# A change to a kernel

A Trainium2 kernel in raw Bass. Each change is traced through the code before it is run; then its result is given, and at the end why.

## The inputs

The reference program's inputs, by name, type and shape:

~~~text
x: float32 [8, 256, 128]
ctx_1024: float32 [8, 64, 128]
mask_SxS2_if1: int32 [256, 64]
mask_BxS2_bk0: bool [8, 64]
L0_xattn_w_sim: float32 [384]
L0_xattn_b_sim: float32 [1]
L0_xattn_W_qv: float32 [512, 128]
L0_xattn_b_qv: float32 [128]
L0_ffn_gate_w: float32 [128, 8]
L0_ffn_gate_b: float32 [8]
L0_ffn_w1: float32 [8, 128, 512]
L0_ffn_b1: float32 [8, 512]
L0_ffn_w2: float32 [8, 512, 128]
L0_ffn_b2: float32 [8, 128]
L1_xattn_Wq: float32 [128, 128]
L1_xattn_bq: float32 [128]
L1_xattn_Wk: float32 [128, 128]
L1_xattn_bk: float32 [128]
L1_xattn_Wv: float32 [128, 128]
L1_xattn_bv: float32 [128]
L1_xattn_Wo: float32 [128, 128]
L1_xattn_bo: float32 [128]
L1_ffn_bn_gamma: float32 [128]
L1_ffn_bn_beta: float32 [128]
L1_ffn_w_q: float32 [2048, 128]
L1_ffn_keys_p: float32 [8, 32, 2, 128]
L1_ffn_down: float32 [8192, 128]
L1_ffn_up: float32 [8192, 128]
L2_xattn_q_w: float32 [128, 128]
L2_xattn_q_b: float32 [128]
L2_xattn_kv_w: float32 [128, 256]
L2_xattn_kv_b: float32 [256]
L2_xattn_proj_w: float32 [128, 128]
L2_xattn_proj_b: float32 [128]
L2_ffn_router_w0: float32 [128, 32]
L2_ffn_wg0: float32 [32, 128, 64]
L2_ffn_wu0: float32 [32, 128, 64]
L2_ffn_wd0: float32 [32, 64, 128]
L2_ffn_router_w1: float32 [128, 32]
L2_ffn_wg1: float32 [32, 128, 64]
L2_ffn_wu1: float32 [32, 128, 64]
L2_ffn_wd1: float32 [32, 64, 128]
L3_xattn_Wq: float32 [128, 1024]
L3_xattn_bq: float32 [1024]
L3_xattn_Wk: float32 [128, 1024]
L3_xattn_bk: float32 [1024]
L3_xattn_Wv: float32 [128, 1024]
L3_xattn_bv: float32 [1024]
L3_xattn_Wo: float32 [1024, 128]
L3_xattn_bo: float32 [128]
L3_xattn_ln_gamma: float32 [128]
L3_xattn_ln_beta: float32 [128]
L3_ffn_gate_w: float32 [64, 128]
L3_ffn_gate_bias: float32 [64]
L3_ffn_We_gate: float32 [64, 128, 64]
L3_ffn_We_up: float32 [64, 128, 64]
L3_ffn_We_down: float32 [64, 64, 128]
L3_ffn_Ws_gate: float32 [128, 64]
L3_ffn_Ws_up: float32 [128, 64]
L3_ffn_Ws_down: float32 [64, 128]
~~~

## The kernel

This version passes the check below. Parts that the changes do not touch are left out, as marked.

~~~python
from contextlib import ExitStack
import concourse.bass as bass
from concourse import mybir
F32 = mybir.dt.float32
F32R = mybir.dt.float32r
BF16 = mybir.dt.bfloat16
I32 = mybir.dt.int32
U32 = mybir.dt.uint32
U8 = mybir.dt.uint8
ALU = mybir.AluOpType
ACT = mybir.ActivationFunctionType
AX = mybir.AxisListType
P = 128
D = 128
B, S, C = 8, 256, 64
T = B * S
NT = T // P
BLK = 512
NB = T // BLK
TPB = BLK // P
H = 16
HC = H * C
# ... lines 23 to 25 left out
E0, F0, K0 = 8, 512, 4
E2, E3, FH = 32, 64, 64
PAIRS = 16
NH, NK = 8, 32
NE = NK * NK
G3, GE, TG = 8, 8, 4
class Tally:
    def __init__(self, eng, sem):
        self.eng, self.sem, self.n = eng, sem, 0
# ... lines 35 to 48 left out
def known(n, least):
    return not isinstance(n, int) or n >= least
# ... lines 51 to 64 left out
COLS = {}
ROWS = {}
def _place(table, names):
    at = 0
    for name, width in names:
# ... lines 70 to 76 left out
class Core:
    def __init__(self, nc, ctx, dram):
        self.nc, self.ctx, self.dram = nc, ctx, dram
        self.own_sems, self.last_sems = [], []
        self.offset = {}
        def sb(name, shape, dt=F32):
            self.offset[name] = nc.sbuf_base
            return ctx.enter_context(nc.sbuf_tensor(name, shape, dt))
        self.X = sb("X", [P, NT, D])
        self.XN = sb("XN", [P, NT, D])
        self.XT = sb("XT", [P, T])
        self.RA = sb("RA", [P, 12288])
        self.RB = sb("RB", [P, 16384])
        self.RC = sb("RC", [P, 8448])
        self.RW = sb("RW", [P, 4096])
        self.identf = sb("identf", [P, P])
        self.identb = sb("identb", [P, P], BF16)
        self.pair_sel = sb("pair_sel", [PARTS * E2, PAIRS, P], BF16)
        self.one_sel = sb("one_sel", [PARTS * E0, E0, P], BF16)
        self.head16 = sb("head16", [P, H])
        self.head2 = sb("head2", [P, 2])
        self.iota = sb("iota", [P, E2])
        self.before = sb("before", [P, G3 * G3])
        self.gates = sb("gates", [P, 2 * E2 + E3])
        self.eps = sb("eps", [P, 1])
        self.cols = sb("cols", [P, NCOLS])
        self.rows = sb("rows", [P, NROWS])
        self.ctxT = sb("ctxT", [P, B * C])
        self.stats = sb("stats", [P, NT, 6])
        self.mom = sb("mom", [P, 8, NT])
        self.region = {"RA": self.RA, "RB": self.RB, "RC": self.RC, "XT": self.XT}
        self.PS = ctx.enter_context(nc.psum_tensor("PS", [P, 8, BLK], F32))
        self.PB = self.PS[:].bitcast(BF16)
    def rounded(self, name, region, at, width, partitions=P):
        return self.nc.alloc_sbuf_tensor_at(name, [partitions, width], F32R, offset=self.offset[region] + 4 * at)[:]
    def sem(self, name):
        self.own_sems.append(self.nc.alloc_semaphore(name=name))
        return self.own_sems[-1]
    def lasting_sem(self, name):
        return self.ctx.enter_context(self.nc.semaphore(name))
# ... lines 117 to 120 left out
    def col(self, name, k=0):
        at, _ = COLS[name]
        return self.cols[:, at + k:at + k + 1]
    def row(self, name):
        at, width = ROWS[name]
        return self.rows[:, at:at + width]
def over(ap, axis, n):
    ap = ap.unsqueeze(axis)
    shape = list(ap.shape)
    shape[axis] = n
    return ap.broadcast_to(shape)
class Norm:
    def __init__(self, k, name, src, turn=True, counted=False):
        self.k, self.src, self.turn = k, src, turn
        self.counted = counted
        self.var_ready = k.sem(f"{name}_var_ready")
        self.std_ready = k.sem(f"{name}_std_ready")
        self.xn_ready = k.sem(f"{name}_xn_ready")
        self.xt_turned = k.sem(f"{name}_xt_turned")
        self.xt_ready = k.sem(f"{name}_xt_ready")
# ... lines 141 to 145 left out
def norm_vector(dve, k, nm, own, loaded=None):
    st, mom = k.stats, k.mom
# ... lines 148 to 162 left out
    for t in range(NT):
        dve.tensor_scalar(k.XN[:, t, :], nm.src[:, t, :], mean[:, t:t + 1], rstd[:, t:t + 1],
                          ALU.subtract, ALU.mult).then_inc(nm.xn_ready, 1)
def norm_scalar(act, k, nm, first=None):
    act.wait_ge(nm.var_ready, 1)
    act.activation(k.mom[:, 6, :], k.mom[:, 4, :], ACT.Sqrt, bias=k.eps[:, 0:1],
                   scale=1.0 / D).then_inc(nm.std_ready, 1)
    if nm.turn:
        if first:
            first()
        for b in range(NB):
            act.wait_ge(nm.xt_turned, b + 1)
            act.activation(k.XT[:, bass.ts(b, BLK)], k.PS[:, b, :], ACT.Copy).then_inc(nm.xt_ready, 1)
def norm_tensor(pe, k, nm, behind=None):
    for t in range(NT):
        pe.wait_ge(nm.xn_ready, t + 1)
        mm = pe.transpose(k.PS[:, t // TPB, bass.ts(t % TPB, P)], k.XN[:, t, :], k.identf[:])
# ... lines 180 to 185 left out
def setup(k):
    nc, dram = k.nc, k.dram
    k.made, k.zeroed = k.lasting_sem("constants_made"), k.lasting_sem("zeroed")
    k.x_loaded = [k.lasting_sem(f"x_loaded{q}") for q in range(NB)]
    k.small_loaded, k.ctx_loaded = k.lasting_sem("small_loaded"), k.lasting_sem("ctx_loaded")
    k.l0x_loaded, k.l0f_loaded = k.lasting_sem("l0x_loaded"), k.lasting_sem("l0f_loaded")
    k.att_loaded, k.keys_loaded = k.lasting_sem("att_loaded"), k.lasting_sem("keys_loaded")
    k.l2f_loaded, k.l3x_loaded = k.lasting_sem("l2f_loaded"), k.lasting_sem("l3x_loaded")
    k.l3f_loaded, k.l3d_loaded = k.lasting_sem("l3f_loaded"), k.lasting_sem("l3d_loaded")
# ... lines 195 to 207 left out
    with nc.Block() as block:
        @block.sync
        def _(sp):
# ... lines 211 to 214 left out
        def _(pool):
# ... lines 216 to 219 left out
def loads(sp, k):
# ... lines 221 to 223 left out
    sp.dma_start(k.rows[:], dram["rows"].broadcast_to([P, NROWS])).then_inc(k.small_loaded, 16)
# ... lines 225 to 228 left out
    sp.dma_start(k.W1_0, dram["w1_0"]).then_inc(k.l0f_loaded, 16)
    sp.dma_start(k.W2_0, dram["w2_0"]).then_inc(k.l0f_loaded, 16)
    sp.dma_start(k.b2_0, dram["b2_0"]).then_inc(k.l0f_loaded, 16)
    sp.dma_start(k.gw0, dram["gw0"]).then_inc(k.l0f_loaded, 16)
# ... lines 233 to 237 left out
    sp.dma_start(k.RC[:, 0:2048], dram["w_q"]).then_inc(k.keys_loaded, 16)
    sp.dma_start(k.RC[:, 2048:2560], dram["keysT"]).then_inc(k.keys_loaded, 16)
    sp.dma_start(k.RC[:, 2560:3584], dram["downT"]).then_inc(k.keys_loaded, 16)
    sp.dma_start(k.RC[:, 3584:4608], dram["up"]).then_inc(k.keys_loaded, 16)
def fills(dve, k):
# ... lines 243 to 245 left out
    dve.memset(k.pair_sel[:], 0.0).then_inc(k.zeroed, 1)
    dve.memset(k.one_sel[:], 0.0).then_inc(k.zeroed, 1)
def additive_masks(dve, k):
    dve.wait_ge(k.att_loaded, 64)
    dve.tensor_scalar(k.mask1_add, k.mask1, 0, FAR, ALU.is_equal, ALU.mult).then_inc(k.masks_made, 1)
    dve.tensor_scalar(k.mask2_add, k.mask2, 0, FAR, ALU.not_equal, ALU.mult).then_inc(k.masks_made, 1)
def constants(pool, k, own):
# ... lines 253 to 255 left out
    own.settle(pool.affine_select(out=k.identb[:], in_=k.identb[:], compare_op=ALU.not_equal, fill=1.0, base=0,
                                  pattern=[[-1, P]], channel_multiplier=1))
    pool.wait_ge(k.zeroed, 5)
    own.settle(pool.affine_select(out=k.head16[:], in_=k.head16[:], compare_op=ALU.is_ge, fill=0.0, base=0,
                                  pattern=[[-(P // H), H]], channel_multiplier=1))
    own.settle(pool.affine_select(out=k.head16[:], in_=k.head16[:], compare_op=ALU.is_ge, fill=0.0,
                                  base=P // H - 1, pattern=[[P // H, H]], channel_multiplier=-1))
# ... lines 263 to 265 left out
    own.settle(pool.affine_select(out=k.before[:], in_=k.before[:], compare_op=ALU.is_gt, fill=0.0, base=0,
                                  pattern=[[1, G3], [-1, G3]], channel_multiplier=0))
    for part in range(PARTS):
        own.settle(pool.affine_select(out=k.pair_sel[:], in_=k.pair_sel[:], compare_op=ALU.not_equal,
                                      fill=1.0, base=-part * E2, pattern=[[-2, PAIRS], [-1, 2], [0, FH]],
                                      channel_multiplier=1))
        own.settle(pool.affine_select(out=k.one_sel[:], in_=k.one_sel[:], compare_op=ALU.not_equal,
                                      fill=1.0, base=-part * E0, pattern=[[-1, E0], [0, P]],
                                      channel_multiplier=1))
# ... lines 275 to 283 stand in the diff
    a_ready, at_turned, at_ready = k.sem("l0x_a_ready"), k.sem("l0x_at_turned"), k.sem("l0x_at_ready")
    mt_ready, bshift, bexp = k.sem("l0x_mt_ready"), k.sem("l0x_bshift"), k.sem("l0x_bexp")
    batt_ready, bc_turned, bc_ready = k.sem("l0x_batt_ready"), k.sem("l0x_bc_turned"), k.sem("l0x_bc_ready")
# ... lines 287 to 289 left out
    R = RB[:, 1536:2048]
    w2b = RB[:, 2048:2176]
    sim = RB[:, 2304:3328].rearrange("p (t c) -> p t c", t=NT)
# ... lines 293 to 306 left out
    SIM, MT, BC, HC = 4, 6, 6, 7
    sim_ps = PS[:, SIM:SIM + 2, :].rearrange("p a (t c) -> p (a t) c", c=C)
    q2 = qmax.rearrange("p (b j) -> p j b", j=2)
    with nc.Block() as block:
        @block.sync
        def _(sp):
            loads(sp, k)
        @block.gpsimd
        def _(pool):
            k.clear_last(pool)
            own = Tally(pool, gps)
            constants(pool, k, own)
# ... lines 319 to 325 stand in the diff
            fills(dve, k)
            norm_vector(dve, k, nm, own, loaded=k.x_loaded)
            own.mark(dve.memset(ones, 1.0))
            dve.wait_ge(k.ctx_loaded, 16)
            dve.wait_ge(k.small_loaded, 64)
            own.settle(dve.tensor_scalar(R, k.ctxT[:], k.col("w_sim", 2), k.col("w_sim", 0), ALU.mult, ALU.add))
            dve.tensor_scalar(w2b, ones, k.col("w_sim", 1), None, ALU.mult).then_inc(w_ready, 1)
# ... lines 333 to 336 left out
            dve.tensor_tensor(sim, sim, over(qmax, 2, C), ALU.subtract).then_inc(shifted, 1)
            dve.wait_ge(mt_ready, 1)
            own.settle(dve.tensor_reduce(bmax, PS[0:B, MT, 0:S], AX.X, ALU.max))
            dve.tensor_scalar(batt, PS[0:B, MT, 0:S], bmax, None, ALU.subtract).then_inc(bshift, 1)
            dve.wait_ge(exped, 1)
            own.settle(dve.tensor_reduce(qsum, sim, AX.X, ALU.add))
            own.settle(dve.reciprocal(qrec, qsum))
            dve.tensor_tensor(sim, sim, over(qrec, 2, C), ALU.mult).then_inc(a_ready, 1)
# ... lines 345 to 352 stand in the diff
            own.settle(dve.tensor_copy(hc, PS[:, HC, 0:B]))
            dve.wait_ge(k.l0x_loaded, 32)
            for b in range(B):
                ins = dve.scalar_tensor_tensor(w14[:, b, :], k.Wqv[:, 3, :], hc[:, b:b + 1], k.Wqv[:, 0, :],
                                               ALU.mult, ALU.add)
            ins.then_inc(w14_ready, 1)
            for q in range(NB):
                dve.wait_ge(hq_done, q + 1)
                dve.tensor_tensor(F3[:, bass.ts(q, BLK)], k.XT[:, bass.ts(q, BLK)], PS[:, q, :],
                                  ALU.mult).then_inc(f3_ready, 1)
# ... lines 363 to 375 left out
        def _(act):
# ... lines 377 to 382 left out
            for q in range(NB):
                act.activation(AT[:, bass.ts(q, BLK)], PS[0:C, q, :], ACT.Copy).then_inc(at_ready, 1)
            for q in range(NB):
# ... lines 386 to 392 stand in the diff
            pe.wait_ge(w_ready, 1)
            pe.wait_ge(nm.xt_ready, NB)
            for t in range(NT):
                b = t // 2
                pe.matmul(sim_ps[:, t, :], k.XT[:, bass.ts(t, P)], R[:, bass.ts(b, C)], start=True, stop=False)
# ... lines 398 to 418 left out
            for b in range(B):
                pe.wait_ge(at_ready, NB)
# ... lines 421 to 425 left out
            pe.wait_ge(hq_ready, NB)
            for t in range(NT):
                o = PS[:, 4 + t // TPB, bass.ts(t % TPB, P)]
                pe.matmul(o, k.XT[:, bass.ts(t, P)], w14[:, t // 2, :], start=True, stop=False)
                pe.matmul(o, HQ[:, bass.ts(t, P)], k.Wqv[:, 1, :], start=False, stop=False)
                mm = pe.matmul(o, F3[:, bass.ts(t, P)], k.Wqv[:, 2, :], start=False, stop=True)
                if t % TPB == TPB - 1:
                    mm.then_inc(out_done, 1)
class Step:
# ... lines 435 to 482 stand in the diff
        self.out_added = k.sem(f"{name}_out_added")
# ... lines 484 to 501 stand in the diff
            self.no.append(n)
# ... lines 503 to 517 stand in the diff
            return j * self.K + (0 if odd else c - 1)
        return None
    def slot_user(self, j, c):
        if 4 <= c < self.even:
            return j * self.K + c - 3
        if known(j, 1):
            return j * self.K - self.K + (self.even - 3 + c if c < 4 else c + 1)
        return None
# ... lines 526 to 531 left out
    def blocks(self, eng, block):
        for g, steps in enumerate(self.passes):
            before = self.passes[max(g - 1, 0)]
            block(g * NB, 0, g, steps, before)
            with eng.Fori(1, NB) as i:
                block(i + g * NB, i, g, steps, steps)
def wait_user(eng, sem, count):
    if count is not None:
        eng.wait_ge(sem, count)
# ... lines 541 to 570 stand in the diff
                n = e.no[c]
                sel, group = st.spread
                wait_user(pe, e.weighted, e.spread_user(j, n))
                if e.spread_user(j, n) is not None and sel.shape[0] <= 32:
                    pe.sem_inc(e.paced, 1)
                pe.matmul(PS[:, e.SPREAD + n % 2, :], sel, r.WT[:, group, bass.ts(i, BLK)], start=True,
                          stop=True).then_inc(e.spread_ready, 1)
            if c >= e.lag:
                if c == e.lag and known(j, 1):
                    pe.wait_ge(e.acc_read, j)
                if c == e.lag and extra is not None:
                    pe.sem_inc(e.paced, 1)
                    extra(pe, i)
                down(j, c - e.lag, steps[c - e.lag])
            elif known(j, 1):
                down(j - 1, K - e.lag + c, before[K - e.lag + c])
            if c == e.lag + 1 and known(j, 1):
                turn()
    e.blocks(pe, block)
    last = len(e.passes) * NB - 1
    for c in range(K - e.lag, K):
        down(last, c, e.passes[-1][c])
    pe.wait_ge(e.acc_read, last + 1)
    turn()
def experts_scalar(act, e):
    PS, K = e.k.PS, e.K
    def copy_sum(blocks):
        act.wait_ge(e.down_done, blocks * K)
        act.activation(e.OT, PS[:, e.ACC, :], ACT.Copy).then_inc(e.acc_read, 1)
    def block(j, i, g, steps, before):
        for c, st in enumerate(steps):
            act.wait_ge(e.gate_ready, j * K + c + 1)
            wait_user(act, e.multiplied if st.up is not None else e.weighted, e.bank_user(j, c))
            act.activation(e.A[c % 2][0:st.rows, :], PS[0:st.rows, e.GATE + c % 2, :], e.func,
# ... lines 605 to 627 stand in the diff
        dve.tensor_tensor(x, x, PS[:, e.TURN, :], ALU.add).then_inc(e.out_added, 1)
    def count_block(blocks, i):
        if count:
            for r in range(TPB):
                count_tile(dve, k, k.X, i * TPB + r, e.out_added, blocks, e.paced_count)
    def block(j, i, g, steps, before):
# ... lines 634 to 675 stand in the diff
        self.k, self.E, self.G, self.R, self.whole = k, experts, groups, NT * groups, whole
        n = NT * groups * experts
        RB = k.RB
        self.rows = lambda at: RB[:, at:at + n].rearrange("p (r e) -> p r e", e=experts)
        self.L, self.W, self.T1, self.T2 = (self.rows(at) for at in (0, 1024, 2048, 3072))
        self.parts = RB[:, 4096:4096 + n * PARTS // 2].bitcast(BF16).rearrange(
            "p (r a e) -> p r a e", a=PARTS, e=experts)
        self.top = RB[:, 5632:5632 + 8 * self.R].rearrange("p (r j) -> p r j", j=8)
        self.at = RB[:, 5888:5888 + 8 * self.R].bitcast(U32).rearrange("p (r j) -> p r j", j=8)
        self.z = RB[:, 6144:6144 + self.R]
        self.rz = RB[:, 6208:6208 + self.R]
        self.WT = RB[0:PARTS * experts, 6272:6272 + groups * T // 2].bitcast(BF16).rearrange(
            "p (g t) -> p g t", g=groups)
        self.WT32 = RB[0:experts, 8320:8320 + T]
        self.logits_ready = k.sem(f"{name}_logits_ready")
        self.shifted = k.sem(f"{name}_route_shifted")
        self.exped = k.sem(f"{name}_route_exped")
        self.parts_ready = k.sem(f"{name}_parts_ready")
        self.parts_turned = k.sem(f"{name}_parts_turned")
        self.wt_ready = k.sem(f"{name}_wt_ready")
        self.logits = k.PS[:, self.LOGITS:self.LOGITS + 2, :].rearrange("p a f -> p (a f)")[:, 0:n]
        self.stores = 2 * groups + (NB if whole else 0)
def route_logits(pe, k, r, nm, gate, b):
    w = r.G * r.E
    pe.wait_ge(nm.xt_ready, b + 1)
    for t in range(TPB * b, TPB * (b + 1)):
        mm = pe.matmul(r.logits[:, bass.ts(t, w)], k.XT[:, bass.ts(t, P)], gate, start=True, stop=True)
    if b == NB - 1:
        mm.then_inc(r.logits_ready, 1)
def route_top2(dve, k, r, own, bias, renormalise):
    dve.wait_ge(r.logits_ready, 1)
    lg = r.logits.rearrange("p (r e) -> p r e", e=r.E)
    if bias is None:
# ... lines 709 to 714 left out
    dve.tensor_tensor(r.W, r.L, r.top[:, :, 0:1].broadcast_to([P, r.R, r.E]), ALU.subtract).then_inc(r.shifted, 1)
# ... lines 716 to 733 left out
def route_parts(dve, r, own):
    for h in range(2):
        rows = slice(h * r.R // 2, (h + 1) * r.R // 2)
        w, left, parts = r.W[:, rows, :], r.T1[:, rows, :], r.parts[:, rows, :, :]
# ... lines 738 to 740 left out
        own.settle(dve.tensor_tensor(left, left, parts[:, :, 1, :], ALU.subtract))
        dve.tensor_copy(parts[:, :, 2, :], left).then_inc(r.parts_ready, 1)
# ... lines 743 to 745 left out
def route_turn(pe, k, r):
    n = PARTS * r.E
    for h in range(2):
        pe.wait_ge(r.parts_ready, h + 1)
        for g in range(r.G):
            for t in range(h * NT // 2, (h + 1) * NT // 2):
                mm = pe.transpose(k.PB[0:n, 2 * g + h, bass.ts(t % 8, P)],
                                  r.parts[:, t * r.G + g, :, :].rearrange("p a e -> p (a e)"), k.identb[:])
            mm.then_inc(r.parts_turned, 1)
    if r.whole:
        for t in range(NT):
            mm = pe.transpose(k.PS[0:r.E, 4 + t // TPB, bass.ts(t % TPB, P)], r.W[:, t, :], k.identf[:])
        mm.then_inc(r.parts_turned, 1)
def route_store(act, k, r):
    n, m = PARTS * r.E, 0
    for h in range(2):
        for g in range(r.G):
            m += 1
            act.wait_ge(r.parts_turned, m)
            act.activation(r.WT[:, g, bass.ts(h, T // 2)], k.PB[0:n, 2 * g + h, :], ACT.Copy).then_inc(r.wt_ready, 1)
    if r.whole:
        act.wait_ge(r.parts_turned, m + 1)
        for q in range(NB):
# ... lines 769 to 783 stand in the diff
    with k.nc.Block() as block:
# ... lines 785 to 804 stand in the diff
        def _(pe):
            pe.wait_ge(k.l0f_loaded, 64)
            norm_tensor(pe, k, nm, behind=lambda b: route_logits(pe, k, r, nm, k.gw0, b))
            route_turn(pe, k, r)
            experts_tensor(pe, ex, r, extra=bias2)
class Heads:
    def __init__(self, name, chunks, wq, wk, wv, wo, bq, bk, bv, scale, head_mask, QT, VT,
                 spare, bk_all, counted, mask=None, per_tile=False):
        self.counted = counted
        self.name, self.chunks, self.spare, self.bk_all = name, chunks, spare, bk_all
        self.wq, self.wk, self.wv, self.wo = wq, wk, wv, wo
        self.bq, self.bk, self.bv, self.scale = bq, bk, bv, scale
        self.head_mask, self.QT, self.VT = head_mask, QT, VT
        self.mask, self.per_tile = mask, per_tile
def heads_attention(k, hd, bias_row, weights_loaded, before=None, after=None):
    nc, PS = k.nc, k.PS
    nm = Norm(k, hd.name, k.X, counted=hd.counted)
    target = k.XN if after else k.X
    s = lambda what: k.sem(f"{hd.name}_{what}")
# ... lines 824 to 830 left out
    NC, HPC = hd.chunks, H // hd.chunks
# ... lines 832 to 851 left out
    with nc.Block() as block:
        if before is not None:
            @block.sync
            def _(sp):
                before(sp)
        @block.vector
        def _(dve):
            own = Tally(dve, vec)
            dve.tensor_tensor(masked_bk.rearrange("p (n h) -> p n h", n=NC), over(hd.bk_all, 2, HPC),
                              over(hd.head_mask, 1, NC), ALU.mult).then_inc(bk_masked, 1)
            norm_vector(dve, k, nm, own)
            if after:
                dve.wait_ge(nm.xt_turned, NB)
# ... lines 865 to 873 left out
            def add_out(n):
                dve.wait_ge(out_ready, n + 1)
                x = target[:, n, :]
                dve.tensor_tensor(x, x, PS[:, OUT, 0:D], ALU.add).then_inc(out_added, 1)
# ... lines 878 to 881 left out
            def step(n, r):
# ... lines 883 to 889 left out
                dve.tensor_tensor(SS[r].rearrange("p (h c) -> p h c", c=C), sv, over(top[r], 2, C),
                                  ALU.subtract).then_inc(shifted, 1)
# ... lines 892 to 914 left out
        def _(act):
# ... lines 916 to 921 left out
            def store_vw(b):
                act.wait_ge(vw_ready, b + 1)
                act.activation(VWflat[:, b, :], vw_ps[b % 2], ACT.Copy).then_inc(vw_stored, 1)
            norm_scalar(act, k, nm, first=store_values)
            act.wait_ge(bk_masked, 1)
            for n, (c, heads) in enumerate(key_jobs):
                if n % 2:
                    act.wait_ge(k_ready, n + 1)
                    for h in heads:
                        at = c * HPC + h
# ... lines 932 to 944 left out
            def step(n, r, ahead):
# ... lines 946 to 950 left out
                act.activation(PT, turn_ps, ACT.Copy).then_inc(p_stored, 1)
# ... lines 952 to 965 left out
        def _(pool):
            k.clear_last(pool)
            pool.wait_ge(v_biased, NC)
            def spread_values(b, r):
# ... lines 970 to 979 left out
                pool.tensor_tensor(o, v, m, ALU.mult).then_inc(v_spread, 1)
            rolled(pool, B, 2, spread_values)
            with pool.Fori(0, NT // 4) as i:
                for r in range(4):
                    pool.wait_ge(summed, i * 4 + r + 1)
                    sv = SS[r].rearrange("p (h c) -> p h c", c=C)
                    pool.tensor_tensor(sv, sv, over(rec[r], 2, C), ALU.mult).then_inc(normed, 1)
# ... lines 987 to 989 left out
        def _(pe):
# ... lines 991 to 1005 left out
            pe.wait_ge(nm.xt_ready, 2)
# ... lines 1007 to 1010 left out
            pe.wait_ge(nm.xt_ready, NB)
# ... lines 1012 to 1094 left out
def narrow_attention(k, n, wa, mask, per_tile, before=None):
    place = k.RW[:, 3 * HC:3 * HC + 512]
    QT = [place[:, bass.ts(r, S)].rearrange("p (c q) -> p c q", c=1) for r in range(2)]
    VT = k.RW[:, 2 * HC:2 * HC + B * C].rearrange("p (c n) -> p c n", c=1)
# ... lines 1099 to 1106 left out
def product_keys(k):
    nc, PS, RA, RB, RC = k.nc, k.PS, k.RA, k.RB, k.RC
    nm = Norm(k, "l1f", k.X, counted=True)
# ... lines 1110 to 1120 left out
    up = RC[:, 3584:4608].rearrange("p (n c) -> p n c", n=8)
    Wf = RC[:, 4608:5120]
    zT = RB[:, :].rearrange("p (n t) -> p n t", n=8)
    A = [RA[:, bass.ts(h, NE)] for h in range(NH)]
    Ssb = [k.RW[:, bass.ts(r, 512)] for r in range(2)]
    M = [k.RW[:, bass.ts(1 + r, 1024)] for r in range(2)]
# ... lines 1127 to 1138 left out
    with nc.Block() as block:
        @block.vector
        def _(dve):
            own = Tally(dve, vec)
            norm_vector(dve, k, nm, own)
            for q in range(NB):
                dve.wait_ge(nm.xt_ready, q + 1)
# ... lines 1146 to 1152 left out
            dve.tensor_tensor(shift[:, 0:1], k.col("beta"), tmp[:, 0:1], ALU.subtract).then_inc(bn_ready, 1)
# ... lines 1154 to 1165 left out
            def weigh(n, r, q):
                dve.wait_ge(g_turned, (n + 1) * NH)
                dve.wait_ge(z_stored, (q + 1) * 8)
                if known(n, 2):
                    dve.wait_ge(out_ready, n - 1)
                dve.tensor_tensor(M[r].rearrange("p (c t) -> p c t", c=8), gt.rearrange("p (c t) -> p c t", c=8),
                                  zT[:, :, bass.ts(n, P)], ALU.mult).then_inc(m_ready, 1)
            def add_out(n):
                dve.wait_ge(out_ready, n + 1)
                dve.tensor_tensor(k.X[:, n, :], k.X[:, n, :], PS[:, OUT, 0:D], ALU.add).then_inc(out_added, 1)
            def step(n, t, q):
# ... lines 1177 to 1182 left out
                for h in range(NH):
                    dve.wait_ge(sig_ready, n * NH + h + 1)
                    dve.scalar_tensor_tensor(A[h], A[h], v8[:, h, 7:8], SG[h % 2], ALU.is_ge,
                                             ALU.mult).then_inc(g_ready, 1)
# ... lines 1187 to 1198 left out
        def _(act):
            act.wait_ge(wf_ready, 1)
            act.activation(Wf, PS[:, WF, :], ACT.Copy).then_inc(wf_stored, 1)
# ... lines 1202 to 1205 left out
            def gelu(m, c, q):
                act.wait_ge(z_ready, m + 1)
                act.activation(zT[:, c, bass.ts(q, BLK)], PS[:, Z + c % 2, :], ACT.Gelu).then_inc(z_stored, 1)
# ... lines 1209 to 1213 left out
            def store_s(n, r):
# ... lines 1215 to 1217 left out
                act.activation(Ssb[r], PS[:, SP, :], ACT.Copy).then_inc(s_stored, 1)
            def sigmoid(n, h):
# ... lines 1220 to 1222 left out
                act.activation(SG[h % 2], A[h], ACT.Sigmoid).then_inc(sig_ready, 1)
# ... lines 1224 to 1243 left out
        def _(pool):
# ... lines 1245 to 1254 left out
        def _(pe):
# ... lines 1256 to 1261 left out
            pe.wait_ge(nm.xt_ready, NB)
# ... lines 1263 to 1287 left out
            def step(n, t, q):
                r = t % 2
                last = isinstance(n, int) and n + TPB >= NT
# ... lines 1291 to 1313 left out
def attention_2(k):
    def load(sp):
        sp.wait_ge(k.l0f_loaded, 64)
        for g in range(2):
            for n, m in enumerate("gud"):
                sp.dma_start(k.RA[:, 6144 * g + 2048 * n:6144 * g + 2048 * (n + 1)],
                             k.dram[f"w{m}2_{g}"]).then_inc(k.l2f_loaded, 16)
    narrow_attention(k, 2, k.Wa[1], k.mask2_add, False, before=load)
# ... lines 1322 to 1337 stand in the diff
        def _(sp):
            sp.wait_ge(k.l2f_loaded, 96)
            sp.wait_ge(ex.acc_read, NB)
            for n, m in enumerate("qkvo"):
                sp.dma_start(k.RA[:, bass.ts(n, 1024)], k.dram[f"w{m}3"]).then_inc(k.l3x_loaded, 16)
# ... lines 1343 to 1367 stand in the diff
class PostNorm:
    def __init__(self, k):
        self.k, self.nm, self.shifted = k, Norm(k, "l3y", k.XN, turn=False, counted=True), k.sem("l3y_shifted")
    def vector(self, dve, own, out_added):
        k = self.k
        dve.wait_ge(out_added, NT)
        norm_vector(dve, k, self.nm, own)
        dve.wait_ge(self.nm.xn_ready, NT)
        own.settle(dve.tensor_tensor(k.XN[:], k.XN[:], over(k.row("ln_gamma"), 1, NT), ALU.mult))
        dve.wait_ge(self.shifted, 1)
        dve.tensor_tensor(k.X[:], k.X[:], k.XN[:], ALU.add)
    def scalar(self, act):
        norm_scalar(act, self.k, self.nm)
    def gpsimd(self, pool):
        k = self.k
        pool.tensor_tensor(k.X[:], k.X[:], over(k.row("ln_beta"), 1, NT), ALU.add).then_inc(self.shifted, 1)
def attention_3(k):
    def load(sp):
        sp.wait_ge(k.keys_loaded, 64)
        sp.wait_ge(k.att_loaded, 64)
        sp.dma_start(k.RC[:, 0:4096], k.dram["wg3"]).then_inc(k.l3f_loaded, 16)
        sp.dma_start(k.RC[:, 4096:8192], k.dram["wu3"]).then_inc(k.l3f_loaded, 16)
        sp.dma_start(k.RC[:, 8192:8256], k.dram["wgs3"]).then_inc(k.l3f_loaded, 16)
        sp.dma_start(k.RC[:, 8256:8320], k.dram["wus3"]).then_inc(k.l3f_loaded, 16)
        sp.dma_start(k.RC[0:FH, 8320:8448], k.dram["wds3"]).then_inc(k.l3f_loaded, 16)
    w = [k.RA[:, bass.ts(n, 1024)] for n in range(4)]
    chunk = lambda a: lambda c: a[:, bass.ts(c, P)]
    QT = [k.RA[:, bass.ts(2 + r, 2048)].rearrange("p (c q) -> p c q", c=8) for r in range(2)]
    VT = k.RA[:, 8192:12288].rearrange("p (c n) -> p c n", c=8)
# ... lines 1397 to 1401 left out
def route_grouped(dve, k, r, own):
# ... lines 1403 to 1447 left out
    own.settle(dve.tensor_scalar(rz, rz, 2.5, None, ALU.mult))
    own.settle(dve.tensor_tensor(tokens(r.W), tokens(r.W), over(rz, 2, E3), ALU.mult))
    route_parts(dve, r, own)
def grouped_experts(k):
# ... lines 1452 to 1468 stand in the diff
        def _(sp):
            sp.dma_start(down, k.dram["wd3"]).then_inc(k.l3d_loaded, 16)
            ov = k.out.rearrange("b (j p) d -> p (b j) d", p=P)
            for q in range(NB):
                sp.wait_ge(ex.out_added, q + 1)
                tiles = slice(TPB * q, TPB * (q + 1))
                sp.dma_start(ov[:, tiles, :], k.X[:, tiles, :]).then_inc(out_stored, 16)
            sp.wait_ge(out_stored, 16 * NB)
# ... lines 1477 to 1491 stand in the diff
        def _(act):
# ... lines 1493 to 1503 stand in the diff
LAYERS = [similarity_attention, gelu_experts, attention_1, product_keys, attention_2, silu_experts,
          attention_3, grouped_experts]
def program(nc, dram, out):
# ... lines 1507 to 1559 left out
def kernel(**inputs):
# ... lines 1561 to 1567 left out
    for name, a in arrays.items():
        dram[name] = nc.dram_tensor(f"in_{name}", a.shape, _mybir.dt.from_np(a.dtype), kind="ExternalInput").ap()
# ... lines 1570 to 1573 left out
~~~

## The check

Each version is built for the chip and then run in the instruction-level simulator with its race detector on. The run must end, and the outputs must be finite and agree with the reference within bounds. A version can fail by a data race, a semaphore race, a deadlock, NaN or inf, wrong values, a read of memory that it has not written, or a refusal by the build. The simulator fills memory that was never written with NaN and refuses most reads of bytes that still belong to an earlier tile.

## Change 1, to the kernel above

~~~diff
--- before.py
+++ after.py
@@ -275,9 +275,6 @@
 def similarity_attention(k):
     nc, PS, RB = k.nc, k.PS, k.RB
     nm = Norm(k, "l0x", k.X)
-    n, fit = E0 * F0, (E0 - 1) * F0
-    split = k.l0f_split = Rests(k, "l0f_w", [("RA", 0, n, "RB", 10496, P), ("RA", n, fit, "RA", 8448, P),
-                                             ("RA", n + fit, F0, "RB", 10496 + n, P)])
     vec, gps = k.sem("l0x_vector"), k.sem("l0x_gpsimd")
     w_ready, sim_ready = k.sem("l0x_w_ready"), k.sem("l0x_sim_ready")
     max_ready, shifted, exped = k.sem("l0x_max_ready"), k.sem("l0x_shifted"), k.sem("l0x_exped")
@@ -319,7 +316,6 @@
             pool.wait_ge(nm.xn_ready, NT)
             pool.wait_ge(k.small_loaded, 64)
             pool.tensor_tensor(k.X[:], k.X[:], over(k.row("b_qv"), 1, NT), ALU.add).then_inc(biased, 1)
-            split.gpsimd(pool)
         @block.vector
         def _(dve):
             own = Tally(dve, vec)
@@ -345,8 +341,6 @@
             dve.wait_ge(bexp, 1)
             own.settle(dve.reciprocal(brec, bsum))
             dve.tensor_scalar(batt, batt, brec, None, ALU.mult).then_inc(batt_ready, 1)
-            dve.wait_ge(k.l0f_loaded, 64)
-            split.vector(dve, 0, 3)
             dve.wait_ge(bc_turned, 1)
             dve.tensor_copy(bcol, PS[:, BC, 0:2 * B].rearrange("p (j b) -> p j b", j=2)).then_inc(bc_ready, 1)
             dve.wait_ge(hc_done, 1)
@@ -386,7 +380,6 @@
                 act.wait_ge(hq_done, q + 1)
                 act.wait_ge(f3_ready, q + 1)
                 act.activation(HQ[:, bass.ts(q, BLK)], PS[:, q, :], ACT.Copy).then_inc(hq_ready, 1)
-            split.scalar(act)
         @block.tensor
         def _(pe):
             norm_tensor(pe, k, nm)
@@ -435,48 +428,17 @@
     def __init__(self, gate, up, down, bias=0.0, spread=None, fresh=True):
         self.gate, self.up, self.down, self.bias = gate, up, down, bias
         self.spread, self.fresh = spread, fresh
-        self.rows = gate[0].shape[1]
-def product3(pe, out, w, x, start, stop):
-    (wh, wl), (xh, xl) = w, x
-    pe.matmul(out, wh, xh, start=start, stop=False)
-    pe.matmul(out, wh, xl, start=False, stop=False)
-    return pe.matmul(out, wl, xh, start=False, stop=stop)
-class Rests:
-    def __init__(self, k, name, parts):
-        self.parts = []
-        for n, (region, at, width, rest_region, rest_at, rows) in enumerate(parts):
-            whole = k.region[region][0:rows, at:at + width]
-            high = k.rounded(f"{name}_high{n}", region, at, width, rows)
-            rest = k.rounded(f"{name}_rest{n}", rest_region, rest_at, width, rows)
-            self.parts.append((whole, high, rest))
-        self.rounded = k.sem(f"{name}_rounded")
-        self.subtracted = k.sem(f"{name}_subtracted")
-        self.ready = k.sem(f"{name}_parts_split")
-    def vector(self, dve, first, last):
-        for whole, high, rest in self.parts[first:last]:
-            dve.tensor_copy(rest, whole).then_inc(self.rounded, 1)
-    def gpsimd(self, pool):
-        for n, (whole, high, rest) in enumerate(self.parts):
-            pool.wait_ge(self.rounded, n + 1)
-            pool.tensor_tensor(rest, whole, rest, ALU.subtract).then_inc(self.subtracted, 1)
-    def scalar(self, act, first=0, last=None):
-        for n, (whole, high, rest) in enumerate(self.parts[first:last], first):
-            act.wait_ge(self.subtracted, n + 1)
-            act.activation(high, whole, ACT.Copy).then_inc(self.ready, 1)
+        self.rows = gate.shape[1]
 class Experts:
     GATE, UP, SPREAD, ACC, TURN = 0, 2, 4, 6, 7
-    def __init__(self, k, name, passes, func, rests, xt, now):
+    def __init__(self, k, name, passes, func):
         self.k, self.passes, self.func = k, passes, func
-        self.rests, self.xt, self.now = rests, xt, now
-        _, self.XH, self.XL = rests.parts[xt]
         self.gate_ready = k.sem(f"{name}_gate_ready")
         self.acted = k.sem(f"{name}_acted")
         self.up_ready = k.sem(f"{name}_up_ready")
         self.multiplied = k.sem(f"{name}_multiplied")
         self.spread_ready = k.sem(f"{name}_spread_ready")
         self.weighted = k.sem(f"{name}_weighted")
-        self.rounded = k.sem(f"{name}_hid_rounded")
-        self.hidden_ready = k.sem(f"{name}_hidden_ready")
         self.down_done = k.sem(f"{name}_down_done")
         self.acc_read = k.sem(f"{name}_acc_read")
         self.out_turned = k.sem(f"{name}_out_turned")
@@ -484,18 +446,11 @@
         self.paced, self.paced_count = k.sem(f"{name}_paced"), k.sem(f"{name}_paced_count")
         self.K = len(passes[0])
         self.A = [k.RW[:, bass.ts(n, BLK)] for n in range(2)]
-        self.M = k.RW[:, bass.ts(2, BLK)]
-        self.OT = k.RW[:, bass.ts(3, BLK)]
+        self.M = [k.RW[:, bass.ts(2 + n, BLK)] for n in range(2)]
+        self.OT = k.RW[:, bass.ts(4, BLK)]
         self.lag = 3
         self.even = self.K // 4 * 4
-        self.HID, self.HIGH, self.REST = [], [], []
-        high = k.rounded(f"{name}_hid_high", "RB", 0, 5 * BLK)
-        rest = k.rounded(f"{name}_hid_rest", "RB", 5 * BLK, 5 * BLK)
-        for c in range(self.K):
-            slot = c % 4 if c < self.even else 4
-            self.HID.append(k.RW[:, bass.ts(4 + c % 2, BLK)])
-            self.HIGH.append(high[:, bass.ts(slot, BLK)])
-            self.REST.append(rest[:, bass.ts(slot, BLK)])
+        self.HID = [k.RB[:, bass.ts(c % 4 if c < self.even else 4, BLK)] for c in range(self.K)]
         self.no, self.last, n = [], {}, -1
         for c, st in enumerate(passes[0]):
             n += st.spread is not None and st.fresh
@@ -503,15 +458,6 @@
             if st.spread is not None:
                 self.last[n] = c
         self.KS = n + 1
-    def vector_rests(self, dve, nm):
-        self.rests.vector(dve, 0, self.xt)
-        dve.wait_ge(nm.xt_ready, NB)
-        self.rests.vector(dve, self.xt, len(self.rests.parts))
-    def scalar_rests(self, act, xt_used):
-        self.rests.scalar(act, 0, self.xt)
-        act.wait_ge(xt_used, 1)
-        self.rests.scalar(act, self.xt, self.now)
-        act.preload_act_table(self.func)
     def bank_user(self, j, c):
         if c >= 2 or known(j, 1):
             odd = self.K % 2 and c == 0
@@ -541,30 +487,27 @@
 def experts_tensor(pe, e, r, extra=None):
     k, K, PS = e.k, e.K, e.k.PS
     def down(j, c, st):
-        pe.wait_ge(e.hidden_ready, j * K + c + 1)
-        rows = slice(0, st.rows)
-        product3(pe, PS[:, e.ACC, :], st.down, (e.HIGH[c][rows, :], e.REST[c][rows, :]),
-                 start=(c == 0 and extra is None), stop=(c == K - 1)).then_inc(e.down_done, 1)
+        pe.wait_ge(e.weighted, j * K + c + 1)
+        pe.matmul(PS[:, e.ACC, :], st.down, e.HID[c][0:st.rows, :], start=(c == 0 and extra is None),
+                  stop=(c == K - 1)).then_inc(e.down_done, 1)
     def turn():
         for r in range(TPB):
             mm = pe.transpose(PS[:, e.TURN, bass.ts(r, P)], e.OT[:, bass.ts(r, P)], k.identf[:])
         mm.then_inc(e.out_turned, 1)
     def block(j, i, g, steps, before):
-        if isinstance(i, int):
-            pe.wait_ge(e.rests.ready, e.now if g == 0 else len(e.rests.parts))
-        if isinstance(j, int) and j == 0:
-            pe.wait_ge(r.wt_ready, r.G)
-        x = (e.XH[:, bass.ts(i, BLK)], e.XL[:, bass.ts(i, BLK)])
+        x = k.XT[:, bass.ts(i, BLK)]
         for c, st in enumerate(steps):
             wait_user(pe, e.acted, e.bank_user(j, c))
             if st.rows < P:
                 pe.sem_inc(e.paced, 1)
-            product3(pe, PS[0:st.rows, e.GATE + c % 2, :], st.gate, x, True, True).then_inc(e.gate_ready, 1)
+            pe.matmul(PS[0:st.rows, e.GATE + c % 2, :], st.gate, x, start=True,
+                      stop=True).then_inc(e.gate_ready, 1)
             if st.up is not None:
                 wait_user(pe, e.multiplied, e.bank_user(j, c))
                 if st.rows < P:
                     pe.sem_inc(e.paced, 1)
-                product3(pe, PS[0:st.rows, e.UP + c % 2, :], st.up, x, True, True).then_inc(e.up_ready, 1)
+                pe.matmul(PS[0:st.rows, e.UP + c % 2, :], st.up, x, start=True,
+                          stop=True).then_inc(e.up_ready, 1)
             if isinstance(j, int) and j == 0 and c == 0:
                 pe.wait_ge(r.wt_ready, r.stores)
             if st.spread is not None and st.fresh:
@@ -605,23 +548,29 @@
                            bias=st.bias).then_inc(e.acted, 1)
             if c == e.lag and known(j, 1):
                 copy_sum(j)
-            later = e.now + c // 2 - 3
-            if isinstance(j, int) and j == 0 and c % 2 == 0 and e.now <= later < len(e.rests.parts):
-                e.rests.scalar(act, later, later + 1)
     e.blocks(act, block)
     copy_sum(len(e.passes) * NB)
 def experts_vector(dve, e, count=True):
     k, PS, K = e.k, e.k.PS, e.K
-    place = lambda slots, c, st: slots[c][0:st.rows, :]
-    def round_hidden(j, c, st):
-        dve.wait_ge(e.weighted, j * K + c + 1)
+    def weigh(j, c, st):
+        hid = e.HID[c][0:st.rows, :]
         wait_user(dve, e.down_done, e.slot_user(j, c))
-        dve.tensor_copy(place(e.HIGH, c, st), place(e.HID, c, st)).then_inc(e.rounded, 1)
-    def round_before(j, c, steps, before):
+        if st.up is None:
+            dve.wait_ge(e.acted, j * K + c + 1)
+            a = e.A[c % 2][0:st.rows, :]
+        else:
+            dve.wait_ge(e.multiplied, j * K + c + 1)
+            a = e.M[c % 2][0:st.rows, :]
+        if st.spread is None:
+            dve.tensor_copy(hid, a).then_inc(e.weighted, 1)
+        else:
+            dve.wait_ge(e.spread_ready, j * e.KS + e.no[c] + 1)
+            dve.tensor_tensor(hid, a, PS[:, e.SPREAD + e.no[c] % 2, :], ALU.mult).then_inc(e.weighted, 1)
+    def weigh_before(j, c, steps, before):
         if c >= 1:
-            round_hidden(j, c - 1, steps[c - 1])
+            weigh(j, c - 1, steps[c - 1])
         elif known(j, 1):
-            round_hidden(j - 1, K - 1, before[K - 1])
+            weigh(j - 1, K - 1, before[K - 1])
     def add_sum(block, i):
         dve.wait_ge(e.out_turned, block)
         x = k.X[:, bass.ts(i, TPB), :].rearrange("p t d -> p (t d)")
@@ -634,42 +583,28 @@
         for c, st in enumerate(steps):
             m = j * K + c
             rows = slice(0, st.rows)
-            a = e.A[c % 2][rows, :]
             if st.up is None:
-                round_before(j, c, steps, before)
-            dve.wait_ge(e.acted, m + 1)
-            if st.up is not None:
+                weigh(j, c, st)
+            else:
+                if e.K % 2 and c == 0:
+                    weigh_before(j, c, steps, before)
+                dve.wait_ge(e.acted, m + 1)
                 dve.wait_ge(e.up_ready, m + 1)
-                if known(j, 1) or c >= 1:
-                    dve.wait_ge(e.weighted, m)
-                dve.tensor_tensor(e.M[rows, :], a, PS[rows, e.UP + c % 2, :], ALU.mult).then_inc(e.multiplied, 1)
-                round_before(j, c, steps, before)
-                dve.wait_ge(e.multiplied, m + 1)
-                a = e.M[rows, :]
-            wait_user(dve, e.hidden_ready, e.bank_user(j, c))
-            hid = place(e.HID, c, st)
-            if st.spread is None:
-                dve.tensor_copy(hid, a).then_inc(e.weighted, 1)
-            else:
-                dve.wait_ge(e.spread_ready, j * e.KS + e.no[c] + 1)
-                dve.tensor_tensor(hid, a, PS[:, e.SPREAD + e.no[c] % 2, :], ALU.mult).then_inc(e.weighted, 1)
+                wait_user(dve, e.weighted, e.bank_user(j, c))
+                dve.tensor_tensor(e.M[c % 2][rows, :], e.A[c % 2][rows, :], PS[rows, e.UP + c % 2, :],
+                                  ALU.mult).then_inc(e.multiplied, 1)
+                if not (e.K % 2 and c == 0):
+                    weigh_before(j, c, steps, before)
             if c == e.lag + 2 and known(j, 1):
                 add_sum(j, (NB - 1) if isinstance(i, int) else i - 1)
             if c == e.lag + 3 and g == len(e.passes) - 1 and not isinstance(i, int):
                 count_block(j, i - 1)
     e.blocks(dve, block)
     last = len(e.passes) * NB - 1
-    round_hidden(last, K - 1, e.passes[-1][K - 1])
+    if e.passes[-1][K - 1].up is not None:
+        weigh(last, K - 1, e.passes[-1][K - 1])
     add_sum(last + 1, NB - 1)
     count_block(last + 1, NB - 1)
-def experts_gpsimd(pool, e):
-    def block(j, i, g, steps, before):
-        for c, st in enumerate(steps):
-            pool.wait_ge(e.rounded, j * e.K + c + 1)
-            wait_user(pool, e.down_done, e.slot_user(j, c))
-            hid, high, rest = (slots[c][0:st.rows, :] for slots in (e.HID, e.HIGH, e.REST))
-            pool.tensor_tensor(rest, hid, high, ALU.subtract).then_inc(e.hidden_ready, 1)
-    e.blocks(pool, block)
 class Route:
     LOGITS = 4
     def __init__(self, k, name, experts, groups, whole=False):
@@ -769,15 +704,13 @@
             act.activation(r.WT32[:, bass.ts(q, BLK)], k.PS[0:r.E, 4 + q, :], ACT.Copy).then_inc(r.wt_ready, 1)
 def gelu_experts(k):
     nm, r = Norm(k, "l0f", k.X, counted=True), Route(k, "l0f", E0, 1, whole=True)
-    rests = Rests(k, "l0f", [("XT", 0, T, "XN", 0, P)])
-    w1, w2, w2_last = (part[1:] for part in k.l0f_split.parts)
-    fit = (E0 - 1) * F0
-    chunk = lambda pair, c: tuple(a[:, bass.ts(c, P)] for a in pair)
-    last = fit // P
-    steps = [Step(chunk(w1, c), None, chunk(w2, c) if c < last else chunk(w2_last, c - last),
+    w1 = k.RA[:, 0:E0 * F0]
+    w2 = k.RA[:, E0 * F0:2 * E0 * F0]
+    chunk = lambda a, c: a[:, bass.ts(c, P)]
+    steps = [Step(chunk(w1, c), None, chunk(w2, c),
                   bias=k.col("b1_0", c), spread=(k.one_sel[:, c // K0, :], 0), fresh=(c % K0 == 0))
              for c in range(E0 * K0)]
-    ex = Experts(k, "l0f", [steps], ACT.Gelu, rests, xt=0, now=1)
+    ex = Experts(k, "l0f", [steps], ACT.Gelu)
     vec = k.sem("l0f_vector")
     def bias2(pe, i):
         pe.matmul(k.PS[:, ex.ACC, :], k.b2_0, r.WT32[:, bass.ts(i, BLK)], start=True, stop=False)
@@ -785,20 +718,17 @@
         @block.gpsimd
         def _(pool):
             k.clear_last(pool)
-            ex.rests.gpsimd(pool)
-            experts_gpsimd(pool, ex)
         @block.vector
         def _(dve):
             own = Tally(dve, vec)
             norm_vector(dve, k, nm, own)
-            ex.vector_rests(dve, nm)
             route_top2(dve, k, r, own, k.row("gate_b"), renormalise=True)
             experts_vector(dve, ex)
         @block.scalar
         def _(act):
             norm_scalar(act, k, nm)
             route_exp(act, r)
-            ex.scalar_rests(act, r.logits_ready)
+            act.preload_act_table(ex.func)
             route_store(act, k, r)
             experts_scalar(act, ex)
         @block.tensor
@@ -1322,16 +1252,13 @@
 def silu_experts(k):
     nm, r = Norm(k, "l2f", k.X, counted=True), Route(k, "l2f", E2, 2)
     n = E2 * FH
-    rests = Rests(k, "l2f", [("RA", 0, 3 * n, "RB", 8320, P), ("XT", 0, T, "XN", 0, P),
-                             *(("RA", (3 + m) * n, n, "RC", m * n, P) for m in range(3))])
     passes = []
     for g in range(2):
-        w = [tuple(a[:, bass.ts(m, n)] for a in rests.parts[0][1:]) for m in range(3)] if g == 0 else \
-            [part[1:] for part in rests.parts[2:]]
-        chunk = lambda pair, c: tuple(a[:, bass.ts(c, P)] for a in pair)
+        w = [k.RA[:, bass.ts(3 * g + m, n)] for m in range(3)]
+        chunk = lambda a, c: a[:, bass.ts(c, P)]
         passes.append([Step(chunk(w[0], c), chunk(w[1], c), chunk(w[2], c), spread=(k.pair_sel[:, c, :], g))
                        for c in range(PAIRS)])
-    ex = Experts(k, "l2f", passes, ACT.Silu, rests, xt=1, now=2)
+    ex = Experts(k, "l2f", passes, ACT.Silu)
     vec = k.sem("l2f_vector")
     with k.nc.Block() as block:
         @block.sync
@@ -1343,25 +1270,22 @@
         @block.gpsimd
         def _(pool):
             k.clear_last(pool)
-            ex.rests.gpsimd(pool)
-            experts_gpsimd(pool, ex)
         @block.vector
         def _(dve):
             own = Tally(dve, vec)
             norm_vector(dve, k, nm, own)
-            dve.wait_ge(k.l2f_loaded, 96)
-            ex.vector_rests(dve, nm)
             route_top2(dve, k, r, own, None, renormalise=False)
             experts_vector(dve, ex)
         @block.scalar
         def _(act):
             norm_scalar(act, k, nm)
             route_exp(act, r)
-            ex.scalar_rests(act, r.logits_ready)
+            act.preload_act_table(ex.func)
             route_store(act, k, r)
             experts_scalar(act, ex)
         @block.tensor
         def _(pe):
+            pe.wait_ge(k.l2f_loaded, 96)
             norm_tensor(pe, k, nm, behind=lambda b: route_logits(pe, k, r, nm, k.gates[:, 0:2 * E2], b))
             route_turn(pe, k, r)
             experts_tensor(pe, ex, r)
@@ -1452,17 +1376,14 @@
     nm, r = Norm(k, "l3f", k.X), Route(k, "l3f", E2, 2)
     n = E3 * FH
     down = k.RB[:, 12288:16384]
-    rests = Rests(k, "l3f", [("RC", 0, n, "RA", 0, P), ("RC", n, n, "RA", n, P), ("RB", 12288, n, "RA", 2 * n, P),
-                             ("RC", 2 * n, 2 * FH, "RB", 9600, P), ("RC", 2 * n + 2 * FH, D, "RB", 9728, FH),
-                             ("XT", 0, T, "XN", 0, P)])
-    weights = [part[1:] for part in rests.parts[:3]]
-    chunk = lambda pair, c: tuple(a[:, bass.ts(c, P)] for a in pair)
-    steps = [Step(*(chunk(pair, c) for pair in weights), spread=(k.pair_sel[:, c % PAIRS, :], c // PAIRS))
+    gate, up = k.RC[:, 0:n], k.RC[:, n:2 * n]
+    chunk = lambda a, c: a[:, bass.ts(c, P)]
+    steps = [Step(chunk(gate, c), chunk(up, c), chunk(down, c), spread=(k.pair_sel[:, c % PAIRS, :], c // PAIRS))
              for c in range(2 * PAIRS)]
-    own_in, own_down = (part[1:] for part in rests.parts[3:5])
-    steps.append(Step(tuple(a[:, 0:FH] for a in own_in), tuple(a[:, FH:2 * FH] for a in own_in), own_down))
+    own = k.RC[:, 2 * n:2 * n + 2 * FH]
+    steps.append(Step(own[:, 0:FH], own[:, FH:2 * FH], k.RC[0:FH, 2 * n + 2 * FH:2 * n + 2 * FH + D]))
     out_stored = k.lasting_sem("out_stored")
-    ex = Experts(k, "l3f", [steps], ACT.Silu, rests, xt=5, now=6)
+    ex = Experts(k, "l3f", [steps], ACT.Silu)
     vec = k.sem("l3f_vector")
     with k.nc.Block() as block:
         @block.sync
@@ -1477,15 +1398,10 @@
         @block.gpsimd
         def _(pool):
             k.clear_last(pool)
-            ex.rests.gpsimd(pool)
-            experts_gpsimd(pool, ex)
         @block.vector
         def _(dve):
             own = Tally(dve, vec)
             norm_vector(dve, k, nm, own)
-            dve.wait_ge(k.l3f_loaded, 80)
-            dve.wait_ge(k.l3d_loaded, 16)
-            ex.vector_rests(dve, nm)
             route_grouped(dve, k, r, own)
             experts_vector(dve, ex, count=False)
         @block.scalar
@@ -1493,11 +1409,13 @@
             norm_scalar(act, k, nm)
             act.wait_ge(r.logits_ready, 1)
             act.activation(r.W.rearrange("p r e -> p (r e)"), r.logits, ACT.Sigmoid).then_inc(r.exped, 1)
-            ex.scalar_rests(act, r.logits_ready)
+            act.preload_act_table(ex.func)
             route_store(act, k, r)
             experts_scalar(act, ex)
         @block.tensor
         def _(pe):
+            pe.wait_ge(k.l3f_loaded, 80)
+            pe.wait_ge(k.l3d_loaded, 16)
             norm_tensor(pe, k, nm, behind=lambda b: route_logits(pe, k, r, nm, k.gates[:, 2 * E2:2 * E2 + E3], b))
             route_turn(pe, k, r)
             experts_tensor(pe, ex, r)
~~~

### Trace

1. The diff in order.
 - `similarity_attention`: the `Rests` object `split` goes, with its three engine calls and the vector wait `dve.wait_ge(k.l0f_loaded, 64)`.
 - `Step.rows` reads `gate.shape[1]`; `product3` and `Rests` go.
 - `Experts`: `rounded` and `hidden_ready` go; `M` becomes two buffers (RW slots 2, 3), `OT` moves to RW slot 4, and `HID` becomes five RB slots.
 - `vector_rests` and `scalar_rests` go.
 - `experts_tensor`: single fp32 matmuls; `down` waits on `weighted`; the opening waits of `block` on `rests.ready` and on `r.wt_ready` go.
 - `experts_scalar`: late splits go. `experts_vector`: `weigh` and `weigh_before` replace the rounding. `experts_gpsimd` goes.
 - `gelu_experts`, `silu_experts`, `grouped_experts`: operands become plain slices of RA, RC and RB; in `silu_experts` and `grouped_experts` the load waits move to the tensor engine.

2. Are the weights present where they are read? Gelu reads RA 0..4095 and 4096..8191, which are the same places the old `Rests` parts named as whole weights. The tensor engine waits `pe.wait_ge(k.l0f_loaded, 64)`, four loads of 16. Silu waits 96 = 6 x 16 and grouped waits 80 = 5 x 16 plus `l3d_loaded` 16, all ahead of the first matmul. The removed vector waits therefore have successors on the only engine that now reads the weights.

3. Shapes. A gate chunk is [128, 128], so `rows` is 128; the last grouped step has gate [128, 64] and down `RC[0:FH, ...]` of 128 columns, against `HID[32][0:64, :]`. Outputs are 512 fp32 columns, one bank. Legal.

4. Do the two M slots hold up? With K = 16 at j = 0, c = 0 writes M[0]; c = 1 writes M[1], then weighs 0; c = 2 waits `weighted` >= `bank_user(0,2)` = 1, which was issued at c = 1. At j = 1, c = 0 the wait is 16 - 1 = 15, given by `weigh(0,14)` at c = 15. With K = 33, j = 1, c = 0: `weigh_before` runs first and gives count 33, then the wait asks for `j*K + 0` = 33. The later guard `if not (e.K % 2 and c == 0)` prevents a second weighing. The tail weighs K - 1 once. Counts agree.

5. Can the postponed weighing deadlock? At position c the tensor engine issues gate c (needs `acted` c - 1), up c (needs `multiplied` c - 1), the spread, then `down(c - 3)`, which waits `weighted` >= c - 2. That is `weigh(c - 3)`, issued at vector position c - 2. `weigh(c - 1)` at vector position c wants `slot_user` = c - 4, the down of step c - 5, issued at tensor position c - 2. No cycle there. The body of `spread_user` is left out; for the steps with an up matmul its bank's former user, step c - 2, is weighed at vector position c - 1, which needs nothing later on the tensor queue than up c - 1.

6. HID slots lie over `r.L` (RB 0..) and `r.W` (RB 1024..). Could a HID write meet the gelu transposes that read `r.W`? Every weighing with a spread waits for `spread_ready`, and that matmul follows `route_turn` on the tensor queue; the Trainium skill's TensorE page says matmuls start and complete in program order. That orders it.

7. Which PSUM banks does routing leave live when the experts begin? `route_turn` writes `k.PB[0:n, 2 * g + h, ...]`: for gelu (G = 1) banks 0 and 1, for the other two (G = 2) banks 0, 2 for h = 0 and 1, 3 for h = 1. With `whole` it also fills banks 4 to 7. The readers are on ScalarE: `act.wait_ge(r.parts_turned, m)` then `act.activation(r.WT[:, g, ...], k.PB[0:n, 2 * g + h, :], ...)`, each incrementing `wt_ready`.

8. What holds the first gate matmul off bank 0? At j = 0, c = 0, `wait_user(pe, e.acted, e.bank_user(0, 0))` receives None, since c < 2 and `known(0, 1)` is false: no wait. `st.rows` is 128, so nothing is paced. The matmul to `PS[0:128, GATE + 0, :]`, bank 0, issues at once after `route_turn`. For silu and grouped, the up matmul to bank 2 follows, again with None. Only afterwards stands `if isinstance(j, int) and j == 0 and c == 0: pe.wait_ge(r.wt_ready, r.stores)`. The old `pe.wait_ge(r.wt_ready, r.G)` sat ahead of both: value 1 covered bank 0 for gelu, value 2 covered banks 0 and 2 for G = 2. It is among the removed lines.

9. Does another chain order them? The last thing `route_turn` waits for is `parts_ready` 2, from VectorE. The printed lines of `route_parts` wait on no ScalarE store, and three of its lines are left out. ScalarE may still be in `preload_act_table` or waiting to read bank 0 while the tensor engine moves on; no printed wait on `wt_ready` precedes the gate. In time the h = 0 store often comes early, because the second half of `route_parts` lies between, but that is timing only. The Trainium skill's PSUM page says a TensorE write with a ScalarE access to one bank and quadrant must be guarded by a semaphore. Here a store's read and an overwrite of the same bytes are unordered.

10. Banks 1 and 3 (h = 1) are first written at c = 1, after the wait for all stores. Banks 4 and 5 (spread) and 6 (ACC) also follow it. The exposure is bank 0, and bank 2 when G = 2.

11. Other removals. OT, overwritten in `copy_sum(j)`, waits `down_done` >= j*K; the preceding turn was issued before those downs, and tensor order settles it. Silu's reload of RA 0..4095 waits `acc_read` >= 4, after all pass-0 downs. These hold.

12. Forecast: step counts, shapes and loads agree. The one open access is the first gate matmul (and the first up matmul) against `route_store`'s reads of banks 0 and 2, first in `gelu_experts`. With the race detector on, this should be reported as a data race, ahead of any effect on values. The doubt is whether the detector judges by ordering or by actual overlap.

Verdict before the run: it fails with a data race (chance of passing: 20 in 100).

### Result

The version failed with a data race.

~~~text
PsumBankConflict: PSUM bank conflict (core 0): PE WRITE(PS) and the earlier Activation READ(PS) both use PSUM bank 0, partitions 0-31, and nothing orders them: the earlier instruction is Activation instruction #22 and engine PE is only synchronized with Activation instructions through #21.
Prior Instruction I-1071 : ACT Activation wait:S[l0f_parts_turned]>=1 out=[dt.bfloat16@RB_set+12544:[[32768, 24], [1, 1024]]] in=[dt.bfloat16@PS_set:[[8192, 24], [1, 1024]], 0, 1, 0] func=ActivationFunctionType.Copy  update:S[l0f_wt_ready]++1
Current Instruction I-1437 :  PE Matmult out=[dt.float32@PS_set:[[4096, 128], [1, 512]]] in=[dt.float32@XT_set:[[2048, 128], [1, 512]], dt.float32@RA_set:[[12288, 128], [1, 128]]] start_tensor_calc=True stop_tensor_calc=True tile_size=(128, 128) tile_position=(0, 0)  update:S[l0f_gate_ready]++1
~~~

## Trying a fix

Steps 8 and 9 found this. I-1071, Activation #22, is the gelu store of PB bank 0, waiting on `l0f_parts_turned` >= 1; I-1437 is the first gate matmul. PE is synchronized only through #21. A wait for `r.G` stores must precede both gate and up, for all three callers.

~~~diff
--- before.py
+++ after.py
@@ -496,4 +496,6 @@
         mm.then_inc(e.out_turned, 1)
     def block(j, i, g, steps, before):
+        if isinstance(j, int) and j == 0:
+            pe.wait_ge(r.wt_ready, r.G)
         x = k.XT[:, bass.ts(i, BLK)]
         for c, st in enumerate(steps):
~~~

The first `r.G` stores read bank 0 for gelu, and banks 0 and 2 when G is 2, so the wait covers the first gate and up writes. Those stores need only `parts_turned`, already issued by `route_turn`, so no deadlock follows; later increments come from the same ScalarE order. The remaining risk is a second fault in the M or HID reuse, or in the left-out `spread_user` and `count_tile`; the recounted waits make that small. Chance of passing: 88 in 100.

The patched version passed the check.

The run confirms that the restored wait removes the reported conflict and that no other fault stops the check; the patched version was not run on a chip. It cures the fault. "must precede both gate and up" is too strong: with G = 2 the first gate writes bank 0 and needs one store, and only the up matmul needs the second. The patch gives up that overlap, and the change's single fp32 matmuls stay.

## Why change 1 failed

The rule, in the message and on the Trainium skill's PSUM page, is that two engines on one bank and quadrant need ordering. In the passing kernel `pe.wait_ge(r.wt_ready, r.G)` at the head of `block` supplied it. By that page an overlap on a chip raises a collision error and bad reads, and an early overwrite would corrupt `r.WT`. Neither version was run on a chip.

The trace in hindsight. Steps 8 and 9 decided it: no wait before the first gate matmul, and the removed `r.G` wait named as the former guard.

Step 11 is false in "the preceding turn was issued before those downs": `turn()` runs at c = 4, after `down(j, 0)` and `down(j, 1)`. The later downs follow it and the full-K wait still covers it, so the closing holds.

Step 5 rests on a left-out `spread_user`, as it says; step 9's remark that the store often comes early is a guess. The message settles step 12's doubt: it objects to missing ordering. The bank 2 exposure for G = 2 was not reported; in the patched version the wait for two stores covers it.

To carry over. When a change removes waits from a kernel that reuses PSUM banks between phases, list each removed wait and find what else orders the old phase's accesses to a bank and quadrant before another engine's first access to it in the next phase. That access's own slot wait may be None on the first trip, as it is for the first gate matmul here.
